# Start-up schedule of a macaron block in raw Bass: dispatch of the Vector engine's scale preparation

A Trainium2 kernel in raw Bass, reviewed for correctness before it was run.

## The reference

~~~python
import numpy as np
import jax
import jax.numpy as jnp
def _softmax(x, axis=-1):
    return jax.nn.softmax(x, axis=axis)
def _gelu(x):
    return jax.nn.gelu(x, approximate=True)
def _silu(x):
    return jax.nn.silu(x)
def _sigmoid(x):
    return jax.nn.sigmoid(x)
def _layernorm(x, axis=-1, eps=1e-05):
    m = jnp.mean(x, axis=axis, keepdims=True)
    v = jnp.var(x, axis=axis, keepdims=True)
    return (x - m) / jnp.sqrt(v + eps)
def _scatter_add(tgt, idx, src, axis=0):
    return tgt.at[idx].add(src)
def _segment_sum(src, seg, n):
    return jax.ops.segment_sum(src, seg, n)
kernel_name = 'mk_macaron_d1_jaxref_r8_9c7f76'
def setup_inputs(seed: int=0):
    np.random.seed(seed)
    _w = jnp.asarray
    def _L0_attn_setup():
        import jax, jax.numpy as jnp
        import numpy as np
        D = 128
        B = 4
        S = 512
        LN_EPS = 1e-05
        def _layer_norm(x, gamma, beta):
            mu = jnp.mean(x, axis=-1, keepdims=True)
            var = jnp.mean(jnp.square(x - mu), axis=-1, keepdims=True)
            return (x - mu) * jax.lax.rsqrt(var + LN_EPS) * gamma + beta
        key = jax.random.key(seed)
        ks = jax.random.split(key, 5)
        scale = 1.0 / np.sqrt(D)
        return {'hidden_states': jax.random.normal(ks[0], (B, S, D), dtype=jnp.float32), 'attention_mask': jnp.ones((B, S), dtype=jnp.int32), 'Wk': jax.random.normal(ks[1], (D, D), dtype=jnp.float32) * scale, 'bk': jnp.zeros((D,), dtype=jnp.float32), 'Wka': jax.random.normal(ks[2], (D, D), dtype=jnp.float32) * scale, 'bka': jnp.zeros((D,), dtype=jnp.float32), 'Wv': jax.random.normal(ks[3], (D, D), dtype=jnp.float32) * scale, 'bv': jnp.zeros((D,), dtype=jnp.float32), 'gamma': jnp.ones((D,), dtype=jnp.float32), 'beta': jnp.zeros((D,), dtype=jnp.float32)}
    _L0_attn_in = _L0_attn_setup()
    def _L0_ffn_setup():
        import jax, jax.numpy as jnp
        import numpy as np
        D_IN, D_HID = (128, 512)
        def _ternary(key, shape):
            return jax.random.randint(key, shape, -1, 2).astype(jnp.float32)
        def _tlin(x, w, s):
            return jnp.einsum('bsi,oi->bso', x, w) * s
        key = jax.random.key(seed)
        ks = jax.random.split(key, 12)
        inv = lambda fan: 1.0 / np.sqrt(fan).astype(np.float32)
        return {'x': jax.random.normal(ks[0], (4, 256, D_IN), dtype=jnp.float32), 'w1_w': _ternary(ks[1], (D_HID, D_IN)), 'w1_s': jax.random.uniform(ks[2], (D_HID,), dtype=jnp.float32) * inv(D_IN), 'w2_w': _ternary(ks[3], (D_HID, D_IN)), 'w2_s': jax.random.uniform(ks[4], (D_HID,), dtype=jnp.float32) * inv(D_IN), 'h1_w': _ternary(ks[5], (D_HID, D_HID)), 'h1_s': jax.random.uniform(ks[6], (D_HID,), dtype=jnp.float32) * inv(D_HID), 'h2_w': _ternary(ks[7], (D_HID, D_HID)), 'h2_s': jax.random.uniform(ks[8], (D_HID,), dtype=jnp.float32) * inv(D_HID), 'w3_w': _ternary(ks[9], (D_IN, D_HID)), 'w3_s': jax.random.uniform(ks[10], (D_IN,), dtype=jnp.float32) * inv(D_HID)}
    _L0_ffn_in = _L0_ffn_setup()
    _d = {'L0_attn_hidden_states': _L0_attn_in['hidden_states'], 'L0_attn_attention_mask': _L0_attn_in['attention_mask'], 'L0_attn_Wk': _L0_attn_in['Wk'], 'L0_attn_bk': _L0_attn_in['bk'], 'L0_attn_Wka': _L0_attn_in['Wka'], 'L0_attn_bka': _L0_attn_in['bka'], 'L0_attn_Wv': _L0_attn_in['Wv'], 'L0_attn_bv': _L0_attn_in['bv'], 'L0_attn_gamma': _L0_attn_in['gamma'], 'L0_attn_beta': _L0_attn_in['beta'], 'L0_ffn_w1_w': _L0_ffn_in['w1_w'], 'L0_ffn_w1_s': _L0_ffn_in['w1_s'], 'L0_ffn_w2_w': _L0_ffn_in['w2_w'], 'L0_ffn_w2_s': _L0_ffn_in['w2_s'], 'L0_ffn_h1_w': _L0_ffn_in['h1_w'], 'L0_ffn_h1_s': _L0_ffn_in['h1_s'], 'L0_ffn_h2_w': _L0_ffn_in['h2_w'], 'L0_ffn_h2_s': _L0_ffn_in['h2_s'], 'L0_ffn_w3_w': _L0_ffn_in['w3_w'], 'L0_ffn_w3_s': _L0_ffn_in['w3_s']}
    _x0 = _d['L0_attn_hidden_states']
    _d['L0_attn_hidden_states'] = jax.random.normal(jax.random.fold_in(jax.random.key(seed), 1), (16, 256, 128), dtype=_x0.dtype)
    del _x0
    return _d
def reference(L0_attn_hidden_states, L0_attn_attention_mask, L0_attn_Wk, L0_attn_bk, L0_attn_Wka, L0_attn_bka, L0_attn_Wv, L0_attn_bv, L0_attn_gamma, L0_attn_beta, L0_ffn_w1_w, L0_ffn_w1_s, L0_ffn_w2_w, L0_ffn_w2_s, L0_ffn_h1_w, L0_ffn_h1_s, L0_ffn_h2_w, L0_ffn_h2_s, L0_ffn_w3_w, L0_ffn_w3_s):
    def _L0_attn_ref(hidden_states, attention_mask, Wk, bk, Wka, bka, Wv, bv, gamma, beta):
        import jax, jax.numpy as jnp
        import numpy as np
        D = 128
        B = 4
        S = 512
        LN_EPS = 1e-05
        def _layer_norm(x, gamma, beta):
            mu = jnp.mean(x, axis=-1, keepdims=True)
            var = jnp.mean(jnp.square(x - mu), axis=-1, keepdims=True)
            return (x - mu) * jax.lax.rsqrt(var + LN_EPS) * gamma + beta
        h = _layer_norm(hidden_states, gamma, beta)
        d_model = h.shape[-1]
        keys = jnp.einsum('bsd,ed->bse', h, Wk) + bk
        values = jnp.einsum('bsd,ed->bse', h, Wv) + bv
        key_att = jnp.einsum('bsd,ed->bse', keys, Wka) + bka
        keys_weight = jnp.exp(key_att / jnp.sqrt(jnp.asarray(d_model, h.dtype)))
        keys_weight = keys_weight / jnp.cumsum(keys_weight, axis=1)
        pooled_keys = jnp.cumsum(keys_weight * keys, axis=1)
        return pooled_keys * values
    def _L0_ffn_ref(x, w1_w, w1_s, w2_w, w2_s, h1_w, h1_s, h2_w, h2_s, w3_w, w3_s):
        import jax, jax.numpy as jnp
        import numpy as np
        D_IN, D_HID = (128, 512)
        def _ternary(key, shape):
            return jax.random.randint(key, shape, -1, 2).astype(jnp.float32)
        def _tlin(x, w, s):
            return jnp.einsum('bsi,oi->bso', x, w) * s
        h = jax.nn.silu(_tlin(x, w1_w, w1_s)) * _tlin(x, w2_w, w2_s)
        h = jax.nn.gelu(_tlin(h, h1_w, h1_s), approximate=False)
        h = jax.nn.gelu(_tlin(h, h2_w, h2_s), approximate=False)
        return _tlin(h, w3_w, w3_s)
    x = L0_attn_hidden_states
    x = x + 0.5 * _L0_ffn_ref(_layernorm(x, axis=-1), L0_ffn_w1_w, L0_ffn_w1_s, L0_ffn_w2_w, L0_ffn_w2_s, L0_ffn_h1_w, L0_ffn_h1_s, L0_ffn_h2_w, L0_ffn_h2_s, L0_ffn_w3_w, L0_ffn_w3_s)
    x = x + _L0_attn_ref(_layernorm(x, axis=-1), L0_attn_attention_mask, L0_attn_Wk, L0_attn_bk, L0_attn_Wka, L0_attn_bka, L0_attn_Wv, L0_attn_bv, L0_attn_gamma, L0_attn_beta)
    x = x + 0.5 * _L0_ffn_ref(_layernorm(x, axis=-1), L0_ffn_w1_w, L0_ffn_w1_s, L0_ffn_w2_w, L0_ffn_w2_s, L0_ffn_h1_w, L0_ffn_h1_s, L0_ffn_h2_w, L0_ffn_h2_s, L0_ffn_w3_w, L0_ffn_w3_s)
    return x
_drawn_inputs = setup_inputs
def setup_inputs(seed=0):
    import zlib
    import numpy as np
    out = dict(_drawn_inputs(seed))
    spreads = {'L0_attn_bk': (0.0, 0.1),
     'L0_attn_bka': (0.0, 0.1),
     'L0_attn_bv': (0.0, 0.1),
     'L0_attn_gamma': (1.0, 0.2),
     'L0_attn_beta': (0.0, 0.1)}
    factors = {}
    for name, (base, spread) in spreads.items():
        noise = np.random.default_rng([zlib.crc32(name.encode()), seed]).standard_normal(out[name].shape)
        drawn = base * np.exp(spread * noise) if base else spread * noise
        out[name] = jnp.asarray(drawn.astype(out[name].dtype))
    for name, factor in factors.items():
        out[name] = (out[name] * factor).astype(out[name].dtype)
    return out
~~~

## The kernel before

This version deadlocked:

~~~text
DeadlockException: Deadlock detected!
simulate(): machine quiescent with 31 timeline(s) still parked — deadlock:
  core 0 I-119: parked on SemWait { wait: SyncWait { sync_type: semaphore, id: 147, ant_name: Some("s_hi1"), wait_mode: sem_ge_imm, wait_value: Some(1), wait_reg: None }, receive_overhead_ns: 35 }
  core 0 I-121: parked on DeviceAcquire { device: Engine { engine: Pool, component: WAIT_STAGE }, role: OTHER, parts: DeviceParts { mask: 65535, mode: 0 } }
  core 0 I-123: parked on DeviceAcquire { device: Engine { engine: Pool, component: WAIT_STAGE }, role: OTHER, parts: DeviceParts { mask: 65535, mode: 0 } }
  core 0 I-125: parked on DeviceAcquire { device: Engine { engine: Pool, component: WAIT_STAGE }, role: OTHER, parts: DeviceParts { mask: 65535, mode: 0 } }
  core 0 I-127: parked on DeviceAcquire { device: Engine { engine: Pool, component: WAIT_STAGE }, role: OTHER, parts: DeviceParts { mask: 65535, mode: 0 } }
  core 0 I-129: parked on DeviceAcquire { device: Engine { engine: Pool, component: WAIT_STAGE }, role: OTHER, parts: DeviceParts { mask: 65535, mode: 0 } }
  core 0 I-131: parked on DeviceAcquire { device: Engine { engine: Pool, component: WAIT_STAGE }, role: OTHER, parts: DeviceParts { mask: 65535, mode: 0 } }
  core 0 I-181: parked on DeviceAcquire { device: Engine { engine: PE, component: WAIT_STAGE }, role: OTHER, parts: DeviceParts { mask: 65535, mode: 0 } }
[cut]
~~~

~~~python
from contextlib import ExitStack
import concourse.bass as bass
from concourse import mybir
P = 128
F32 = mybir.dt.float32
F32R = mybir.dt.float32r
I32 = mybir.dt.int32
U16 = mybir.dt.uint16
ALU = mybir.AluOpType
ACT = mybir.ActivationFunctionType
AX_X = mybir.AxisListType.X
TOK = 512
SUB = TOK // P
ACT_Z = 2
EPS = 1e-5
WARM_UP = 10
VEC = {"s1": (0, 4), "s2": (4, 4), "sh1": (8, 4), "sh2": (12, 4), "s3": (16, 1),
       "gamma": (17, 1), "beta": (18, 1), "bk": (19, 1), "bka": (20, 1), "bv": (21, 1)}
NVEC = 22
START = {
    "PE": (
        "",
        "t p1.0 p1.1 p1.2 p1.3 flag:sum",
    ),
    "ACT": (
        "zwait z",
        "t hi:h1.0 hi:h1.1 tanh.0 bits:h2.0 tanh.1 high1.0 bits:h2.1 tanh.2 high1.1 bits:w3 tanh.3 high1.2 high1.3",
    ),
    "DVE": (
        "stats aggr veps scales bits:w1 norm",
        "bits:w2 t bits:h1.0 bits:h1.1 bits:h1.2 gate.0 bits:h1.3 up.0 gate.1 up.1 bits:h2.2 bits:h2.3 "
        "flag:raise gate.2 flag:copy up.2 gate.3 up.3 low1.3 stats aggr veps",
    ),
}
FIRST_STEP = {
    "PE": "p2a.0 p2a.1 p2b.0 p2b.1 p2.2 p2.3 t p1.0 p1.1 p3.0 p1.2 p3.1 p1.3 p3.2 p3.3",
    "ACT": "gelu2.0 high2.0 gelu2.1 high2.1 1:zwait 1:z gelu2.2 high2.2 t gelu2.3 tanh.0 high2.3 tanh.1 high1.0 "
           "gelu3.0 high1.1 tanh.2 high3.0 gelu3.1 tanh.3 high1.2 high3.1 high1.3 zwait gelu3.2 z high3.2 gelu3.3 "
           "high3.3",
    "DVE": "low2.0 1:norm low2.1 low2.2 t low2.3 gate.0 up.0 gate.1 up.1 low1.0 low1.1 gate.2 up.2 low3.0 gate.3 "
           "up.3 stats low1.2 low3.1 aggr low1.3 veps low3.2 norm low3.3",
}
ORDER = {
    "PE": (
        "p2.0 p2.1 t p2.2 p1.0 p1.1 p2.3 a:t p1.2 p4 p1.3 a:keys p3.0 p3.1 dt a:logits p3.2 p3.3",
        "t p2.0 p2.1 p1.0 p1.1 p4 p2.2 a:values p2.3 b:t dt p1.2 p1.3 a:dt p3.0 b:keys p3.1 p3.2 p3.3 "
        "b:logits",
        "p4 p2.0 p2.1 t p2.2 p1.0 dt b:values p1.1 p2.3 p1.2 b:dt p3.0 p1.3 p3.1 p3.2 p3.3",
        "p2.0 p2.1 t p2.2 p1.0 p2.3 p1.1 p1.2 p4 p3.0 p3.1 p1.3 p3.2 dt p3.3",
    ),
    "ACT": (
        "gelu2.0 t high2.0 gelu2.1 high2.1 a:zwait gelu2.2 tanh.0 a:z high2.2 tanh.1 gelu2.3 a:t tanh.2 "
        "high1.0 zwait high2.3 high1.1 z tanh.3 high1.2 p4 a:keys gelu3.0 high1.3 high3.0 gelu3.1 a:logits "
        "high3.1 gelu3.2 gelu3.3 high3.2 high3.3",
        "t b:zwait gelu2.0 gelu2.1 b:z high2.0 tanh.0 high2.1 gelu2.2 p4 tanh.1 high2.2 gelu2.3 high1.0 b:t "
        "high1.1 high2.3 tanh.2 tanh.3 b:keys gelu3.0 high1.2 gelu3.1 high3.0 high3.1 high1.3 gelu3.2 "
        "high3.2 zwait gelu3.3 high3.3 b:logits z",
        "gelu2.0 p4 high2.0 gelu2.1 t high2.1 tanh.0 gelu2.2 high2.2 tanh.1 gelu2.3 high1.0 high2.3 high1.1 "
        "tanh.2 gelu3.0 high3.0 tanh.3 gelu3.1 high3.1 high1.2 gelu3.2 high3.2 high1.3 gelu3.3 zwait "
        "high3.3 z",
        "gelu2.0 t gelu2.1 high2.0 high2.1 tanh.0 gelu2.2 high2.2 gelu2.3 high2.3 tanh.1 tanh.2 high1.0 "
        "gelu3.0 zwait high1.1 p4 high3.0 gelu3.1 tanh.3 high1.2 high3.1 gelu3.2 high1.3 high3.2 gelu3.3 z "
        "high3.3",
    ),
    "DVE": (
        "a:stats a:aggr a:veps t low2.0 a:norm stats low2.1 gate.0 up.0 aggr veps gate.1 low2.2 up.1 gate.2 "
        "low1.0 up.2 low2.3 low1.1 gate.3 up.3 low1.2 norm dt low3.0 low1.3 b:stats a:cumsum b:aggr b:veps "
        "low3.1 a:recip.0 low3.2 low3.3",
        "t a:recip.1 a:weight b:norm gate.0 low2.0 a:weight_keys up.0 low2.1 a:pool a:values gate.1 low2.2 "
        "up.1 dt low1.0 low1.1 low2.3 gate.2 up.2 gate.3 a:dt stats up.3 aggr veps low3.0 low3.1 low3.2 "
        "norm low1.2 low3.3 low1.3 b:cumsum b:recip.0",
        "b:recip.1 low2.0 t b:weight low2.1 b:weight_keys gate.0 b:pool dt up.0 gate.1 b:values low2.2 up.1 "
        "low2.3 low1.0 b:dt gate.2 stats up.2 gate.3 low3.0 low1.1 aggr up.3 veps low3.1 low1.2 low1.3 norm "
        "low3.2 low3.3",
        "stats t low2.0 aggr low2.1 gate.0 veps up.0 low2.2 low2.3 gate.1 norm up.1 low1.0 low1.1 gate.2 "
        "up.2 low3.0 gate.3 up.3 low1.2 low3.1 low1.3 dt low3.2 low3.3",
    ),
}
POOL_FIRST = 3
AHEAD = {"stats": 2, "aggr": 2, "veps": 2, "norm": 2, "zwait": 2, "z": 2, "t": 1, "p1": 1, "tanh": 1, "gate": 1,
         "up": 1, "high1": 1, "low1": 1, "p4": -1, "dt": -1}
def macaron_block(nc, x, w1t, w2t, h1t, h2t, w3t, wkt, wkat, wvt, vecs, out, seq):
    D = wkt.shape[0]
    ntok = x.shape[1] // D * P
    HID = w1t.shape[1]
    MC = HID // P
    NT = ntok // TOK
    NB = ntok // P
    SCALE = float(D) ** -0.5
    assert D == P and TOK % seq == 0
    with ExitStack() as ctx:
        def sb(name, shape, dt=F32):
            return ctx.enter_context(nc.sbuf_tensor(name, shape, dt))
        def bank(name):
            return ctx.enter_context(nc.psum_tensor(name, [P, TOK], F32))
        def sem(name):
            return ctx.enter_context(nc.semaphore(name))
        x_sb = sb("x_sb", [P, 2 * NB * D])
        vec = sb("vec", [P, NVEC])
        names = {"w1": (1, HID), "w2": (1, HID), "h1": (MC, HID), "h2": (MC, HID), "w3": (MC, D)}
        raw = {n: sb(f"raw_{n}", [P, k * m]) for n, (k, m) in names.items()}
        whi = {n: sb(f"hi_{n}", [P, k * m], F32R) for n, (k, m) in names.items()}
        wk = sb("wk", [P, D])
        wka = sb("wka", [P, D])
        wv = sb("wv", [P, D])
        ident = sb("ident", [P, P])
        ones = sb("ones", [P, seq])
        half = sb("half", [P, SUB])
        s1_half = sb("s1_half", [P, MC])
        s12_half = sb("s12_half", [P, MC])
        s3_half = sb("s3_half", [P, 1])
        bka_s = sb("bka_s", [P, 1])
        parts = [(n, k) for n in ("w1", "w2", "h1", "h2", "w3") for k in range(MC if n[0] == "h" else 1)]
        bits = sb("bits", [P, len(parts)])
        seen = sb("seen", [P, HID])
        inexact = sb("inexact", [P, 1])
        flag_i = sb("flag_i", [P, 1], I32)
        stats = sb("stats", [P, SUB, 6])
        mv = sb("mv", [P, SUB, 2])
        veps = sb("veps", [P, SUB])
        fence = sb("fence", [P, 1])
        primed = sb("primed", [P, 1])
        neg_mean = sb("neg_mean", [P, SUB])
        rstd = sb("rstd", [P, SUB])
        nmr = sb("nmr", [P, SUB])
        z = sb("z", [P, TOK])
        xn_first = sb("xn_first", [P, TOK])
        xn_hi = sb("xn_hi", [P, TOK], F32R)
        xn_lo = sb("xn_lo", [P, TOK], F32R)
        tanh_b = [sb(f"tanh_{i}", [P, TOK]) for i in range(2)]
        gate_b = [sb(f"gate_{i}", [P, TOK]) for i in range(2)]
        full1 = [sb(f"full1_{i}", [P, TOK]) for i in range(2)]
        full23 = [sb(f"full23_{i}", [P, TOK]) for i in range(2)]
        act_hi = {n: sb(f"act{n}_hi", [P, MC, TOK], F32R) for n in (1, 2, 3)}
        act_lo = {n: sb(f"act{n}_lo", [P, MC, TOK], F32R) for n in (1, 2, 3)}
        delta = sb("delta", [P, TOK])
        adelta = sb("adelta", [P, TOK])
        h_t = sb("h_t", [P, TOK])
        keys = sb("keys", [P, TOK])
        kw = sb("kw", [P, TOK])
        csum = sb("csum", [P, TOK])
        rcsum = sb("rcsum", [P, TOK])
        wgt = sb("wgt", [P, TOK])
        wgt_keys = sb("wgt_keys", [P, TOK])
        pooled = sb("pooled", [P, TOK])
        gate_ps = [bank(f"gate_ps{i}") for i in range(2)]
        up_ps = [bank(f"up_ps{i}") for i in range(2)]
        hid_ps = [bank(f"hid_ps{i}") for i in range(2)]
        y_ps = bank("y_ps")
        xt_ps = bank("xt_ps")
        s_x0, s_x1t, s_xr, s_vec, s_w1, s_w2, s_w3, s_watt, s_out = (
            sem(n) for n in ("s_x0", "s_x1t", "s_xr", "s_vec", "s_w1", "s_w2", "s_w3", "s_watt", "s_out"))
        s_h1 = [sem(f"s_h1_{k}") for k in range(MC)]
        s_h2 = [sem(f"s_h2_{k}") for k in range(MC)]
        s_const = sem("s_const")
        s_small = sem("s_small")
        s_whi = {n: sem(f"s_whi_{n}") for n in names}
        s_bits = sem("s_bits")
        s_inexact = sem("s_inexact")
        s_bn, s_mv, s_ve, s_pow, s_z, s_t = (sem(n) for n in ("s_bn", "s_mv", "s_ve", "s_pow", "s_z", "s_t"))
        s_nmr, s_za, s_t_half = sem("s_nmr"), sem("s_za"), sem("s_t_half")
        s_xhi, s_xlo = sem("s_xhi"), sem("s_xlo")
        s_fps = sem("s_fps")
        s_flag = sem("s_flag")
        s_p1, s_tanh, s_gate, s_full1 = (sem(n) for n in ("s_p1", "s_tanh", "s_gate", "s_full1"))
        s_p = {n: sem(f"s_p{n}") for n in (2, 3)}
        s_gelu = {n: sem(f"s_gelu{n}") for n in (2, 3)}
        s_hi = {n: sem(f"s_hi{n}") for n in (1, 2, 3)}
        s_lo = {n: sem(f"s_lo{n}") for n in (1, 2, 3)}
        s_p4, s_delta, s_dt, s_x1 = (sem(n) for n in ("s_p4", "s_delta", "s_dt", "s_x1"))
        s_ht, s_key, s_keysb, s_att, s_kw, s_val = (
            sem(n) for n in ("s_ht", "s_key", "s_keysb", "s_att", "s_kw", "s_val"))
        s_cs, s_rc, s_wg, s_wgk, s_pool, s_adelta, s_at, s_x2 = (
            sem(n) for n in ("s_cs", "s_rc", "s_wg", "s_wgk", "s_pool", "s_adelta", "s_at", "s_x2"))
        def act_z(t):
            return 1 if isinstance(t, int) and t == 0 else ACT_Z
        def loaded(n, k):
            return {"w1": s_w1, "w2": s_w2, "w3": s_w3, "h1": s_h1[k], "h2": s_h2[k]}[n]
        def part(of, n, k):
            return of[n][:, k * HID:(k + 1) * HID]
        def col(name, m=0):
            return vec[:, VEC[name][0] + m:VEC[name][0] + m + 1]
        def wblk(parts, name, k, m):
            n = names[name][1]
            return parts[name][:, k * n + m * P:k * n + (m + 1) * P]
        def xblk(t, j):
            return x_sb[:, bass.ds(t * TOK + j * P, P)]
        def gate_home(T, m):
            return y_ps if isinstance(T, int) and (T, m) == (0, 2) else gate_ps[m % 2]
        def up_home(T, m):
            return hid_ps[1] if isinstance(T, int) and (T, m) == (0, 2) else up_ps[m % 2]
        def low_halves(n, k):
            return part(raw, n, k).bitcast(U16).rearrange("p (c two) -> p c two", two=2)[:, :, 0]
        block = ctx.enter_context(nc.Block())
        @block.sync
        def _(eng):
            def xload(t0, t1, s):
                eng.dma_start(x_sb[:, t0 * TOK:t1 * TOK], x[:, t0 * TOK:t1 * TOK]).then_inc(s, 16)
            xload(0, 1, s_x0)
            eng.dma_start(raw["w2"][:, :], w2t).then_inc(s_w2, 16)
            for k in (0, 2):
                eng.dma_start(part(raw, "h1", k), h1t[:, k * HID:(k + 1) * HID]).then_inc(s_h1[k], 16)
            xload(1, 2, s_x1t)
            for k in range(MC):
                eng.dma_start(part(raw, "h2", k), h2t[:, k * HID:(k + 1) * HID]).then_inc(s_h2[k], 16)
            eng.dma_start(raw["w3"][:, :], w3t).then_inc(s_w3, 16)
            eng.wait_ge(s_h2[MC - 1], 16)
            eng.wait_ge(s_w3, 16)
            xload(2, NT, s_xr)
            for dst, src in ((wk, wkt), (wka, wkat), (wv, wvt)):
                eng.dma_start(dst[:, :], src).then_inc(s_watt, 16)
            with eng.Fori(0, NT) as t:
                eng.wait_ge(s_x1, t + (NT + 1))
                eng.dma_start(out[:, bass.ds(t * TOK, TOK)],
                              x_sb[:, bass.ds(t * TOK + NT * TOK, TOK)]).then_inc(s_out, 16)
            eng.wait_ge(s_out, 16 * NT)
        @block.gpsimd
        def _(eng):
            for s in (s_adelta, s_x2, s_wgk, s_za):
                eng.sem_inc(s, 1)
            eng.memset(ident[:, :], 0.0).then_inc(s_const, 1)
            eng.memset(ones[:, :], 1.0).then_inc(s_const, 1)
            eng.memset(half[:, :], -0.5).then_inc(s_const, 1)
            eng.wait_ge(s_const, 3)
            eng.affine_select(out=ident[:, :], in_=ident[:, :], compare_op=ALU.not_equal, fill=1.0,
                              base=0, pattern=[[-1, P]], channel_multiplier=1).then_inc(s_const, 1)
            def norm(n):
                eng.wait_ge(s_ve, n + 1)
                eng.wait_ge(s_za, n + 1)
                eng.tensor_tensor(rstd[:, :], veps[:, :], half[:, :], ALU.pow).then_inc(s_pow, 1)
                eng.wait_ge(s_pow, n + 1)
                eng.tensor_tensor(nmr[:, :], neg_mean[:, :], rstd[:, :], ALU.mult).then_inc(s_nmr, 1)
            def hi(n, k):
                eng.wait_ge(loaded(n, k), 16)
                eng.tensor_copy(part(whi, n, k), part(raw, n, k)).then_inc(s_whi[n], 1)
            def low1(m):
                eng.wait_ge(s_hi[1], m + 1)
                eng.tensor_tensor(act_lo[1][:, m, :], full1[m % 2][:, :], act_hi[1][:, m, :].bitcast(F32),
                                  ALU.subtract).then_inc(s_lo[1], 1)
            norm(0)
            hi("h1", 2)
            hi("h1", 3)
            hi("w1", 0)
            hi("w2", 0)
            hi("h2", 0)
            for m in range(POOL_FIRST):
                low1(m)
                hi("h2", m + 1)
            norm(1)
            hi("w3", 0)
            with eng.Fori(2, 3 * NT) as n:
                norm(n)
        GROUP, ATT = 3, 2
        FIRST = 2
        LOOPS = NT // ATT
        assert FIRST + GROUP * LOOPS + 2 == 2 * NT
        def schedule(engine, emit, start):
            def step(i, order, L):
                for item in order.split():
                    which, _, stage = item.rpartition(":")
                    stage, _, chunk = stage.partition(".")
                    chunk = int(chunk) if chunk else None
                    if which in ("hi", "bits", "flag"):
                        emit(which, chunk, stage, L)
                    elif which.isdigit():
                        emit(stage, chunk, int(which), L)
                    elif which and L is not None:
                        emit("att_" + stage, chunk, ATT * L + "ab".index(which), L)
                    elif not which:
                        t = i + AHEAD.get(stage, 0)
                        if not isinstance(t, int) or 0 <= t < 2 * NT:
                            emit(stage, chunk, t, L)
            eng, orders = {"PE": nc.tensor, "ACT": nc.scalar, "DVE": nc.vector}[engine], ORDER[engine]
            if start:
                step(-2, START[engine][0], None)
                step(-1, START[engine][1], None)
                return
            step(0, FIRST_STEP[engine], None)
            for i in range(1, FIRST):
                step(i, orders[GROUP], None)
            with eng.Fori(0, LOOPS) as L:
                for s in range(GROUP):
                    step(GROUP * L + (FIRST + s), orders[s], L)
            for i in range(2 * NT - 2, 2 * NT + 1):
                step(i, orders[GROUP], None)
        class Uses:
            def __init__(self, start, per_loop):
                self.n, self.per_loop, self.loop_base = start, per_loop, None
            def peek(self, L):
                if L is not None and self.loop_base is None:
                    self.loop_base = self.n
                if L is None and self.loop_base is not None:
                    assert self.n == self.loop_base + self.per_loop
                    self.n, self.loop_base = self.n + (LOOPS - 1) * self.per_loop, None
                return self.n if L is None else L * self.per_loop + self.n
            def next(self, L):
                n = self.peek(L)
                self.n += 1
                return n
        @block.tensor
        def _(eng):
            def products(ps, blocks, done, general, first=True, last=True):
                seq_ = []
                for name, k, m, hi, lo in blocks:
                    for a, ready in (hi, lo):
                        if general:
                            seq_.append((wblk(raw, name, k, m), a.bitcast(F32), ready))
                        else:
                            seq_.append((wblk(whi, name, k, m), a, ready))
                for n, (w, a, ready) in enumerate(seq_):
                    if ready is not None:
                        eng.wait_ge(*ready)
                    mm = eng.matmul(ps, w, a, start=(first and n == 0), stop=(last and n == len(seq_) - 1))
                if done is not None:
                    mm.then_inc(done, 1)
            def layer(n, T, k, wait):
                c = MC * T + k + 1
                return ((act_hi[n][:, k, :], (s_hi[n], c) if wait else None),
                        (act_lo[n][:, k, :], (s_lo[n], c) if wait else None))
            def transpose4(dst, src, done, js=range(SUB)):
                for j in js:
                    mm = eng.transpose(dst[:, j * P:(j + 1) * P], src[:, j * P:(j + 1) * P], ident[:, :])
                mm.then_inc(done, 1)
            def p1(T, m, general):
                c = MC * T + m
                if isinstance(T, int) and T == 1 and m == 0:
                    eng.wait_ge(s_whi["w1"], 1)
                    eng.wait_ge(s_whi["w2"], 1)
                if isinstance(T, int) and (T, m) == (1, 0):
                    eng.wait_ge(s_full1, 1)
                else:
                    eng.wait_ge(s_full1, c - 1)
                hi, lo = (xn_hi[:, :], (s_xhi, T + 1)), (xn_lo[:, :], (s_xlo, T + 1))
                if m > 0:
                    hi, lo = (hi[0], None), (lo[0], None)
                products(gate_ps[m % 2][:, :], [("w1", 0, m, hi, lo)], None, general)
                products(up_ps[m % 2][:, :], [("w2", 0, m, (hi[0], None), (lo[0], None))], s_p1, general)
            def p1_first(m):
                if m == 0:
                    eng.wait_ge(s_w1, 16)
                    eng.wait_ge(s_w2, 16)
                    eng.wait_ge(s_xhi, 1)
                    eng.wait_ge(s_xlo, 1)
                if m == 3:
                    eng.wait_ge(s_full1, 2)
                eng.matmul(gate_home(0, m)[:, :], wblk(raw, "w1", 0, m), xn_first[:, :], start=True, stop=True)
                eng.matmul(up_home(0, m)[:, :], wblk(raw, "w2", 0, m), xn_first[:, :], start=True,
                           stop=True).then_inc(s_p1, 1)
            def p23(n, T, m, general, ks=range(MC)):
                prev, w = (1, "h1") if n == 2 else (2, "h2")
                first, last = ks[0] == 0, ks[-1] == MC - 1
                if isinstance(T, int) and T == 0 and m == 0 and first:
                    eng.wait_ge(s_whi[w], MC)
                if isinstance(T, int) and (n, T, m) == (2, 0, 1) and first:
                    eng.wait_ge(s_full1, 3)
                if not first:
                    pass
                elif n == 2 and m < 2:
                    if not (isinstance(T, int) and T == 0):
                        eng.wait_ge(s_gelu[3], MC * T - MC + m + 3)
                elif n == 3 and m < 2:
                    eng.wait_ge(s_gelu[2], MC * T + m + 3)
                else:
                    eng.wait_ge(s_gelu[n], MC * T + m - 1)
                products(hid_ps[m % 2][:, :], [(w, k, m, *layer(prev, T, k, wait=(m == 0))) for k in ks],
                         s_p[n] if last else None, general, first, last)
            def flag_sum():
                eng.wait_ge(s_inexact, 1)
                eng.matmul(hid_ps[0][0:1, 0:1], inexact[:, 0:1], ones[:, 0:1], start=True, stop=True).then_inc(s_fps, 1)
            def stages(general, transposed, xt_reader):
                norms = Uses(transposed, GROUP + ATT)
                last = {"xt": xt_reader, "y": [(s_gate, 3)], "inside": False}
                def free(bank, reader):
                    for s, n in last[bank]:
                        eng.wait_ge(s, n)
                    last[bank] = [reader]
                def emit(stage, chunk, t, L):
                    if L is not None and not last["inside"]:
                        last.update(xt=[(s_xlo, GROUP * L + FIRST), (s_adelta, ATT * L + 1)],
                                    y=[(s_x1, GROUP * L + (FIRST - 1)), (s_x2, ATT * L + 1)], inside=True)
                    if L is None and last["inside"]:
                        last.update(xt=[(s_xlo, 2 * NT - 1), (s_adelta, NT + 1)],
                                    y=[(s_x1, 2 * NT - 3), (s_x2, NT + 1)], inside=False)
                    if stage == "flag":
                        flag_sum()
                    elif stage == "p1" and isinstance(t, int) and t == 0:
                        p1_first(chunk)
                    elif stage == "p1":
                        p1(t, chunk, general)
                    elif stage in ("p2a", "p2b"):
                        p23(2, t, chunk, general, range(0, 2) if stage == "p2a" else range(2, MC))
                    elif stage in ("p2", "p3"):
                        p23(int(stage[1]), t, chunk, general)
                    elif stage in ("t", "att_t"):
                        n = norms.next(L)
                        eng.wait_ge(s_z, n + 1)
                        eng.wait_ge(s_za, n + 2)
                        free("xt", (s_xlo if stage == "t" else s_ht, t + 1))
                        if isinstance(t, int) and t == 0:
                            transpose4(xt_ps, z, s_t, range(0, SUB // 2))
                            transpose4(y_ps, z, s_t_half, range(SUB // 2, SUB))
                        else:
                            transpose4(xt_ps, z, s_t)
                    elif stage == "p4":
                        if isinstance(t, int) and t == 0:
                            eng.wait_ge(s_whi["w3"], 1)
                        free("y", (s_delta, t + 1))
                        products(y_ps[:, :], [("w3", k, 0, *layer(3, t, k, wait=True)) for k in range(MC)],
                                 s_p4, general)
                    elif stage == "dt":
                        free("y", (s_x1, t + 1))
                        transpose4(y_ps, delta, s_dt)
                    elif stage == "att_keys":
                        free("xt", (s_keysb, t + 1))
                        eng.wait_ge(s_watt, 48)
                        eng.matmul(xt_ps[:, :], wk[:, :], h_t[:, :], start=True, stop=True).then_inc(s_key, 1)
                    elif stage == "att_logits":
                        free("xt", (s_kw, t + 1))
                        eng.matmul(xt_ps[:, :], wka[:, :], keys[:, :], start=True, stop=True).then_inc(s_att, 1)
                    elif stage == "att_values":
                        free("xt", (s_adelta, t + 2))
                        eng.matmul(xt_ps[:, :], wv[:, :], h_t[:, :], start=True, stop=True).then_inc(s_val, 1)
                    elif stage == "att_dt":
                        eng.wait_ge(s_adelta, t + 2)
                        free("y", (s_x2, t + 2))
                        transpose4(y_ps, adelta, s_at)
                return emit
            eng.wait_ge(s_const, 4)
            for _ in range(WARM_UP):
                eng.matmul(y_ps[0:1, 0:seq], ones[:, 0:1], ones[:, :], start=True, stop=True)
            schedule("PE", stages(False, 0, []), True)
            with eng.register("flag") as flag:
                eng.wait_ge(s_flag, 1)
                eng.reg_load(flag, flag_i[0:1, 0:1])
                with eng.If_eq(flag, 0):
                    schedule("PE", stages(False, 1, [(s_xhi, 1), (s_xlo, 1)]), False)
                with eng.Else():
                    schedule("PE", stages(True, 1, [(s_xhi, 1), (s_xlo, 1)]), False)
        @block.scalar
        def _(eng):
            eng.dma_start(raw["w1"][:, :], w1t).then_inc(s_w1, 16)
            eng.dma_start(vec[:, :], vecs).then_inc(s_vec, 16)
            for k in (1, 3):
                eng.dma_start(part(raw, "h1", k), h1t[:, k * HID:(k + 1) * HID]).then_inc(s_h1[k], 16)
            eng.wait_ge(s_const, 3)
            eng.activation(primed[:, :], half[:, 0:1], ACT.Gelu)
            def hi(n, k):
                eng.wait_ge(loaded(n, k), 16)
                eng.activation(part(whi, n, k), part(raw, n, k), ACT.Copy).then_inc(s_whi[n], 1)
            def tanh(T, m):
                c = MC * T + m
                if isinstance(T, int) and c == 0:
                    eng.wait_ge(s_small, 4)
                eng.wait_ge(s_p1, c + 1)
                if not (isinstance(T, int) and c < 2):
                    eng.wait_ge(s_gate, c - 1)
                eng.activation(tanh_b[m % 2][:, :], gate_home(T, m)[:, :], ACT.Tanh,
                               scale=s1_half[:, m:m + 1]).then_inc(s_tanh, 1)
            def high1(T, m):
                eng.wait_ge(s_full1, MC * T + m + 1)
                eng.activation(act_hi[1][:, m, :], full1[m % 2][:, :], ACT.Copy).then_inc(s_hi[1], 1)
            def gelu(n, T, m):
                eng.wait_ge(s_p[n], MC * T + m + 1)
                if n == 2 and m < 2:
                    if not (isinstance(T, int) and T == 0):
                        eng.wait_ge(s_lo[3], MC * T - MC + m + 3)
                elif n == 3 and m < 2:
                    eng.wait_ge(s_lo[2], MC * T + m + 3)
                else:
                    eng.wait_ge(s_lo[n], MC * T + m - 1)
                eng.activation(full23[m % 2][:, :], hid_ps[m % 2][:, :], ACT.Gelu,
                               scale=col("sh1" if n == 2 else "sh2", m)).then_inc(s_gelu[n], 1)
            def high23(n, T, m):
                eng.wait_ge(s_gelu[n], MC * T + m + 1)
                eng.activation(act_hi[n][:, m, :], full23[m % 2][:, :], ACT.Copy).then_inc(s_hi[n], 1)
            def or_bits(n, k):
                eng.wait_ge(loaded(n, k), 16)
                q = parts.index((n, k))
                eng.activation(seen[:, :], low_halves(n, k), ACT.Copy, accum_out=bits[:, q:q + 1]).then_inc(s_bits, 1)
            def z_blocks(t):
                for j in range(act_z(t)):
                    zz = eng.activation(z[:, j * P:(j + 1) * P], xblk(t, j), ACT.Identity, bias=nmr[:, j:j + 1],
                                        scale=rstd[:, j:j + 1])
                zz.then_inc(s_za, 1)
            norms, z_norms = Uses(0, GROUP + ATT), Uses(0, GROUP + ATT)
            def emit(stage, chunk, t, L):
                if stage == "hi":
                    hi(t, chunk or 0)
                elif stage == "bits":
                    or_bits(t, chunk or 0)
                elif stage == "tanh":
                    tanh(t, chunk)
                elif stage == "high1":
                    high1(t, chunk)
                elif stage in ("zwait", "att_zwait"):
                    n = z_norms.next(L)
                    eng.wait_ge(s_nmr, n + 1)
                    if not isinstance(n, int) or n > 0:
                        eng.wait_ge(s_t, n)
                elif stage in ("z", "att_z"):
                    z_blocks(t)
                elif stage in ("gelu2", "gelu3"):
                    gelu(int(stage[-1]), t, chunk)
                elif stage in ("high2", "high3"):
                    high23(int(stage[-1]), t, chunk)
                elif stage == "p4":
                    eng.wait_ge(s_p4, t + 1)
                    eng.activation(delta[:, :], y_ps[:, :], ACT.Copy, scale=s3_half[:, 0:1]).then_inc(s_delta, 1)
                elif stage == "t":
                    eng.wait_ge(s_t, norms.next(L) + 1)
                    if isinstance(t, int) and t == 0:
                        eng.activation(xn_first[:, 0:TOK // 2], xt_ps[:, 0:TOK // 2], ACT.Copy).then_inc(s_xhi, 1)
                    else:
                        eng.activation(xn_hi[:, :], xt_ps[:, :], ACT.Copy).then_inc(s_xhi, 1)
                elif stage == "att_t":
                    eng.wait_ge(s_t, norms.next(L) + 1)
                    eng.activation(h_t[:, :], xt_ps[:, :], ACT.Identity, bias=col("beta"),
                                   scale=col("gamma")).then_inc(s_ht, 1)
                elif stage == "att_keys":
                    eng.wait_ge(s_key, t + 1)
                    eng.wait_ge(s_wgk, t + 1)
                    eng.activation(keys[:, :], xt_ps[:, :], ACT.Identity, bias=col("bk")).then_inc(s_keysb, 1)
                elif stage == "att_logits":
                    eng.wait_ge(s_att, t + 1)
                    eng.activation(kw[:, :], xt_ps[:, :], ACT.Exp, bias=bka_s[:, 0:1],
                                   scale=SCALE).then_inc(s_kw, 1)
            schedule("ACT", emit, True)
            schedule("ACT", emit, False)
        @block.vector
        def _(eng):
            def scales():
                eng.wait_ge(s_vec, 16)
                eng.tensor_scalar(s1_half[:, :], vec[:, 0:MC], 0.5, None, ALU.mult).then_inc(s_small, 1)
                eng.tensor_scalar(s3_half[:, :], col("s3"), 0.5, None, ALU.mult).then_inc(s_small, 1)
                eng.tensor_scalar(bka_s[:, :], col("bka"), SCALE, None, ALU.mult).then_inc(s_small, 1)
                eng.wait_ge(s_small, 3)
                eng.tensor_tensor(s12_half[:, :], s1_half[:, :], vec[:, 4:4 + MC], ALU.mult).then_inc(s_small, 1)
            def or_bits(n, k):
                eng.wait_ge(loaded(n, k), 16)
                q = parts.index((n, k))
                eng.tensor_reduce(bits[:, q:q + 1], low_halves(n, k), AX_X, ALU.max).then_inc(s_bits, 1)
            def raise_flag():
                eng.wait_ge(s_bits, len(parts))
                eng.tensor_reduce(inexact[:, :], bits[:, :], AX_X, ALU.max).then_inc(s_inexact, 1)
            def copy_flag():
                eng.wait_ge(s_fps, 1)
                eng.tensor_copy(flag_i[0:1, :], hid_ps[0][0:1, 0:1]).then_inc(s_flag, 1)
            def norm_stats(t):
                for j in range(SUB):
                    eng.bn_stats(stats[:, j, :], xblk(t, j)).then_inc(s_bn, 1)
            def norm_aggr(n):
                eng.wait_ge(s_bn, SUB * n + SUB)
                eng.memset(fence[:, :], 0.0)
                for j in range(SUB):
                    eng.bn_aggr(mv[:, j, :], stats[:, j, :]).then_inc(s_mv, 1)
            def norm_veps(n, a, b):
                eng.wait_ge(s_mv, SUB * n + SUB)
                eng.tensor_scalar(neg_mean[:, :], mv[:, :, 0], -1.0, None, ALU.mult)
                eng.tensor_scalar(veps[:, :], mv[:, :, 1], a, b, ALU.mult, ALU.add).then_inc(s_ve, 1)
            def norm_apply(n, t):
                if isinstance(n, int) and n == 0:
                    eng.wait_ge(s_pow, 1)
                else:
                    eng.wait_ge(s_nmr, n + 1)
                    eng.wait_ge(s_t, n)
                for j in range(act_z(t), SUB):
                    zz = eng.tensor_scalar(z[:, j * P:(j + 1) * P], xblk(t, j), mv[:, j, 0:1], rstd[:, j:j + 1],
                                           ALU.subtract, ALU.mult)
                zz.then_inc(s_z, 1)
            def gate(T, m):
                c = MC * T + m
                eng.wait_ge(s_tanh, c + 1)
                if not (isinstance(T, int) and c < 2):
                    eng.wait_ge(s_full1, c - 1)
                eng.scalar_tensor_tensor(gate_b[m % 2][:, :], tanh_b[m % 2][:, :], 1.0, gate_home(T, m)[:, :],
                                         ALU.add, ALU.mult).then_inc(s_gate, 1)
            def up(T, m):
                c = MC * T + m
                eng.wait_ge(s_gate, c + 1)
                if not (isinstance(T, int) and c < 2):
                    eng.wait_ge(s_lo[1], c - 1)
                eng.scalar_tensor_tensor(full1[m % 2][:, :], up_home(T, m)[:, :], s12_half[:, m:m + 1],
                                         gate_b[m % 2][:, :], ALU.mult, ALU.mult).then_inc(s_full1, 1)
            def low(n, T, m):
                eng.wait_ge(s_hi[n], MC * T + m + 1)
                if n == 1 and isinstance(T, int) and T == 0:
                    eng.wait_ge(s_lo[1], POOL_FIRST)
                full = full1 if n == 1 else full23
                eng.tensor_tensor(act_lo[n][:, m, :], full[m % 2][:, :], act_hi[n][:, m, :].bitcast(F32),
                                  ALU.subtract).then_inc(s_lo[n], 1)
            def batches():
                return [slice(b * seq, (b + 1) * seq) for b in range(TOK // seq)]
            norms = {stage: Uses(0, GROUP + ATT) for stage in ("aggr", "veps", "norm")}
            x2_adds = Uses(0, ATT)
            def emit(stage, chunk, t, L):
                if stage == "bits":
                    or_bits(t, chunk or 0)
                elif stage == "flag":
                    (raise_flag if t == "raise" else copy_flag)()
                elif stage == "scales":
                    scales()
                elif stage == "stats":
                    if L is None and t == 0:
                        eng.wait_ge(s_x0, 16)
                    elif L is None and t == 1:
                        eng.wait_ge(s_x1t, 16)
                    elif L is None and t == 2:
                        eng.wait_ge(s_xr, 16)
                    elif L is not None:
                        eng.wait_ge(s_x2, x2_adds.peek(L) + 1)
                    elif t >= NT:
                        eng.wait_ge(s_x2, NT + 1)
                    norm_stats(t)
                elif stage == "att_stats":
                    eng.wait_ge(s_x1, t + 1)
                    norm_stats(t)
                elif stage in ("aggr", "att_aggr"):
                    norm_aggr(norms["aggr"].next(L))
                elif stage == "veps":
                    norm_veps(norms["veps"].next(L), 1.0, EPS)
                elif stage == "att_veps":
                    norm_veps(norms["veps"].next(L), 1.0 + EPS, EPS * EPS)
                elif stage in ("norm", "att_norm"):
                    norm_apply(norms["norm"].next(L), t)
                elif stage == "t" and isinstance(t, int) and t == 0:
                    eng.wait_ge(s_t_half, 1)
                    eng.tensor_copy(xn_first[:, TOK // 2:], y_ps[:, TOK // 2:]).then_inc(s_xlo, 1)
                elif stage == "t":
                    eng.wait_ge(s_xhi, t + 1)
                    eng.tensor_tensor(xn_lo[:, :], xt_ps[:, :], xn_hi[:, :].bitcast(F32),
                                      ALU.subtract).then_inc(s_xlo, 1)
                elif stage == "gate":
                    gate(t, chunk)
                elif stage == "up":
                    up(t, chunk)
                elif stage in ("low1", "low2", "low3"):
                    low(int(stage[-1]), t, chunk)
                elif stage == "dt":
                    eng.wait_ge(s_dt, t + 1)
                    xt = x_sb[:, bass.ds(t * TOK, TOK)]
                    eng.tensor_tensor(xt, xt, y_ps[:, :], ALU.add).then_inc(s_x1, 1)
                elif stage == "att_cumsum":
                    eng.wait_ge(s_kw, t + 1)
                    for b in batches():
                        cs = eng.tensor_tensor_scan(csum[:, b], ones[:, :], kw[:, b], 0.0, ALU.mult, ALU.add)
                    cs.then_inc(s_cs, 1)
                elif stage == "att_recip":
                    eng.wait_ge(s_cs, t + 1)
                    b = batches()[chunk]
                    eng.reciprocal(rcsum[:, b], csum[:, b]).then_inc(s_rc, 1)
                elif stage == "att_weight":
                    eng.wait_ge(s_rc, (t + 1) * (TOK // seq))
                    eng.tensor_tensor(wgt[:, :], kw[:, :], rcsum[:, :], ALU.mult).then_inc(s_wg, 1)
                elif stage == "att_weight_keys":
                    eng.wait_ge(s_wg, t + 1)
                    eng.tensor_tensor(wgt_keys[:, :], wgt[:, :], keys[:, :], ALU.mult).then_inc(s_wgk, 1)
                elif stage == "att_pool":
                    eng.wait_ge(s_wgk, t + 2)
                    for b in batches():
                        pl = eng.tensor_tensor_scan(pooled[:, b], ones[:, :], wgt_keys[:, b], 0.0,
                                                    ALU.mult, ALU.add)
                    pl.then_inc(s_pool, 1)
                elif stage == "att_values":
                    eng.wait_ge(s_pool, t + 1)
                    eng.wait_ge(s_x2, t + 1)
                    eng.wait_ge(s_val, t + 1)
                    eng.scalar_tensor_tensor(adelta[:, :], xt_ps[:, :], col("bv"), pooled[:, :],
                                             ALU.add, ALU.mult).then_inc(s_adelta, 1)
                elif stage == "att_dt":
                    x2_adds.next(L)
                    eng.wait_ge(s_at, t + 1)
                    eng.tensor_tensor(x_sb[:, bass.ds(t * TOK + NT * TOK, TOK)], x_sb[:, bass.ds(t * TOK, TOK)],
                                      y_ps[:, :], ALU.add).then_inc(s_x2, 1)
            schedule("DVE", emit, True)
            schedule("DVE", emit, False)
def kernel(**inputs):
    import numpy as _np
    import concourse.bacc as _bacc
    from concourse import mybir as _mybir
    from concourse.bass_utils import run_bass_kernel_spmd as _run
    def get(n):
        return _np.asarray(inputs[n])
    X = get("L0_attn_hidden_states")
    nb, seq, D = X.shape
    def blocks(a):
        return _np.ascontiguousarray(a.reshape(-1, P, a.shape[1]).transpose(1, 0, 2).reshape(P, -1))
    arrays = {"x": blocks(X.reshape(nb * seq, D))}
    for n, src in (("w1t", "L0_ffn_w1_w"), ("w2t", "L0_ffn_w2_w"), ("h1t", "L0_ffn_h1_w"), ("h2t", "L0_ffn_h2_w"),
                   ("w3t", "L0_ffn_w3_w"), ("wkt", "L0_attn_Wk"), ("wkat", "L0_attn_Wka"), ("wvt", "L0_attn_Wv")):
        arrays[n] = blocks(get(src).T)
    cols = [get(f"L0_ffn_{n}_s").reshape(-1, P).T for n in ("w1", "w2", "h1", "h2", "w3")]
    cols += [get(f"L0_attn_{n}").reshape(1, P).T for n in ("gamma", "beta", "bk", "bka", "bv")]
    arrays["vecs"] = _np.ascontiguousarray(_np.concatenate(cols, axis=1))
    nc = _bacc.Bacc("TRN2", target_bir_lowering=False, num_devices=1)
    args = [nc.dram_tensor(n, a.shape, _mybir.dt.from_np(a.dtype), kind="ExternalInput").ap()
            for n, a in arrays.items()]
    out = nc.dram_tensor("out", arrays["x"].shape, F32, kind="ExternalOutput").ap()
    macaron_block(nc, *args, out, seq)
    r = _run(nc, [arrays], core_ids=[0])
    return r.results[0]["out"].reshape(P, -1, D).transpose(1, 0, 2).reshape(nb, seq, D)
~~~

## The change

The kernel runs FFN, cumulative attention and FFN over eight 512-token tiles on five hand-synchronised engines, with the orders of PE, ACT and DVE written as strings of stage names. The previous version deadlocked in start-up because the token that prepares the halved scale vectors was treated as a tile stage with a negative tile number and so was never emitted. The change writes it as `vec:scales`, adds `vec` to the prefixes that are emitted unconditionally, and has the Vector engine's emitter call `scales()` for it.

~~~diff
--- before.py
+++ after.py
@@ -26,9 +26,9 @@
         "zwait z",
         "t hi:h1.0 hi:h1.1 tanh.0 bits:h2.0 tanh.1 high1.0 bits:h2.1 tanh.2 high1.1 bits:w3 tanh.3 high1.2 high1.3",
     ),
     "DVE": (
-        "stats aggr veps scales bits:w1 norm",
+        "stats aggr veps vec:scales bits:w1 norm",
         "bits:w2 t bits:h1.0 bits:h1.1 bits:h1.2 gate.0 bits:h1.3 up.0 gate.1 up.1 bits:h2.2 bits:h2.3 "
         "flag:raise gate.2 flag:copy up.2 gate.3 up.3 low1.3 stats aggr veps",
     ),
 }
@@ -259,9 +259,9 @@
                 for item in order.split():
                     which, _, stage = item.rpartition(":")
                     stage, _, chunk = stage.partition(".")
                     chunk = int(chunk) if chunk else None
-                    if which in ("hi", "bits", "flag"):
+                    if which in ("hi", "bits", "flag", "vec"):
                         emit(which, chunk, stage, L)
                     elif which.isdigit():
                         emit(stage, chunk, int(which), L)
                     elif which and L is not None:
@@ -596,9 +596,9 @@
                 if stage == "bits":
                     or_bits(t, chunk or 0)
                 elif stage == "flag":
                     (raise_flag if t == "raise" else copy_flag)()
-                elif stage == "scales":
+                elif stage == "vec":
                     scales()
                 elif stage == "stats":
                     if L is None and t == 0:
                         eng.wait_ge(s_x0, 16)
~~~

## The check

The check is the build for the chip, then a run in the instruction-level simulator with its race detector on. The run must end, and the outputs must be finite and agree with the reference within bounds. The ways it can end:

A. it passes
B. a data race: two accesses to the same memory (SBUF, PSUM or DRAM) that nothing orders, a PSUM bank conflict among them
C. a semaphore race: a wait that different increments can meet, or an increment or clear that is not ordered with a wait and can change what the wait sees
D. deadlock or hang: instructions wait on each other for ever, whether the build finds the cycle, the simulator stops, or the run times out
E. NaN or inf turns up in an output or on the way
F. wrong values: finite, but they differ from the reference by more than the check allows
G. a read of memory that was never written or still holds another tile's data, or an access out of bounds
H. the build refuses the kernel: no space, an operand or instruction that the hardware rules do not allow, or a check of the builder such as low-precision accumulation
I. the chip stops the program with an error

## The review, before the run

**The change.** Before, `scales` had no prefix and `AHEAD.get` gave 0, so in `step(-2, ...)` its tile was -2 and `0 <= t < 2 * NT` dropped it. `s_small` stayed at 0, and ACT's `eng.wait_ge(s_small, 4)` in `tanh` never passed. No `tanh` meant no `up`, no `high1` and no `s_hi1`, which is where Pool was parked. Now `rpartition(":")` gives `vec` and `scales`, the emit is unconditional, and `stage == "vec"` calls `scales()`. That gives 3+1 increments of `s_small`. DVE reads `s12_half` in `up.0` only after `s_tanh`, which follows ACT's `s_small` wait. ACT's reads of `vec`, `s3_half` and `bka_s` are covered by the same wait.

**Start-up beyond the old stall.** This part had never run, so it needs the closest tracing.
- `s_bits`: DVE gives w1, w2, h1.0-3, h2.2 and h2.3 (8). ACT gives h2.0, h2.1 and w3 (3). That is 11 = `len(parts)`. ACT reaches `bits:w3` after `high1.1`, which needs only `up.1`, and that precedes `flag:raise`.
- `flag:copy` needs PE's `flag:sum` after `p1.3`, which needs `s_full1` 2. `hid_ps[0]` is reused only after `s_flag`.
- Pool `low1(0..2)` gives `s_lo1` 1 to 3. DVE `low1.3` waits for `POOL_FIRST` first, so the increments are ordered. `up.2` and `up.3` need 1 and 2.
- Borrowed banks: `y_ps` is written by `p1_first(2)` after `s_xlo`, and `p4(0)` waits `(s_gate, 3)`. `hid_ps[1]` is read by `up.2`, and `p2a.1` waits `s_full1` 3.
- `p1(1,0)` waits `s_full1` 1. This is enough because m=2 of tile 0 used other banks. `p1(1,1)` waits 4.
- `z` for tile 1: ACT rewrites columns 0-255 after `s_t` 1. DVE rewrites 256-511 after its own earlier `s_t_half` wait.
- `neg_mean`: `norm_apply(0)` waits only `s_pow`. However, `veps(1)` follows the `s_t_half` wait, which implies `s_za` 2 and hence `s_nmr` 1.
- `s_whi["h1"]` gets 2 from ACT and 2 from Pool, and PE waits for all 4.

**FIRST_STEP and step 1.** No wait cycle was found. For example, `high2.3` follows `tanh.0(1)`, which needs `p1.0(1)`, issued before `p3.0`. `zwait` for tile 2 needs `veps(2)`, which precedes `low3.2`. `p2a` and `p2b` hold two groups open, but in separate banks.

**Loop.** Norm numbers agree: DVE and ACT's `z_norms` enter with 4 uses, PE and ACT's `norms` with 3, and each adds 5 per trip. PE's last transpose is n=23, waiting `s_z` 24 and `s_za` 25.
- The loop-entry wait `(s_xlo, GROUP * L + FIRST)` is one low for `xt_ps`. PE's preceding `p1.0` already waited `T + 1` (3 at L=0), so it is safe.
- In `p1.0 p2.3`, `act_hi[1]` could be overwritten early, but every ACT order puts `high1.0` after `gelu2.3`, which waits for `p2.3`.
- `y_ps` alternates through `s_delta`, `s_x1` and `s_x2` with matching counts. After the loop, 13 and 9 are right.
- `h_t`, `keys`, `kw` and `adelta` reuse is guarded by PE order, `s_wgk` and `s_x2`.
- `stats` of tiles 8 and up follows all earlier `att_dt` adds through `x2_adds.peek(L) + 1`.
- Output waits `t + (NT+1)` cover final `s_x1` values 9 to 16.

**Numerics.** SiLU through tanh with `s1*s2/2` is right. The folded double layer norm `v(1+e)+e²` is right. `bka` is scaled before Exp, and the scans run per 256-token batch.

**Least trusted.** ACT's `or_bits`, a strided uint16 Copy with `accum_out` and `then_inc(s_bits, 1)`, and the PE register branch both lie past the old stall. They built, but the earlier run gives no evidence that they execute cleanly.

A 79%, B 7%, C 3%, D 4%, E 1%, F 3%, G 2%, H 1%, I 0%

Forecast: A

## The result

The version failed with a data race.

~~~text
RaceCondition: Single-core race (core 0)
WRITE(seen) without proper synchronization with prior op WRITE(seen) which is Activation instruction #11, but this WRITE is only synchronized with Activation instructions through #10.
Prior Instruction I-2391 : ACT Activation wait:S[s_h2_0]>=16 out=[dt.float32@seen_set:[[512, 128], [1, 512]], dt.float32@bits_set+6:[[11, 128], [1, 1]]] in=[dt.uint16@raw_h2_set:[[4096, 128], [2, 512]], 0, 1, 0] func=ActivationFunctionType.Copy  update:S[s_bits]++1
Current Instruction I-2397 : ACT Activation wait:S[s_h2_1]>=16 out=[dt.float32@seen_set:[[512, 128], [1, 512]], dt.float32@bits_set+7:[[11, 128], [1, 1]]] in=[dt.uint16@raw_h2_set+1024:[[4096, 128], [2, 512]], 0, 1, 0] func=ActivationFunctionType.Copy  update:S[s_bits]++1
~~~

## The repair

A later version passed the same check. Against the failing version:

~~~diff
--- before.py
+++ after.py
@@ -112,7 +112,7 @@
         bka_s = sb("bka_s", [P, 1])
         parts = [(n, k) for n in ("w1", "w2", "h1", "h2", "w3") for k in range(MC if n[0] == "h" else 1)]
         bits = sb("bits", [P, len(parts)])
-        seen = sb("seen", [P, HID])
+        seen = {(n, k): sb(f"seen_{n}_{k}", [P, HID]) for n, k in (("h2", 0), ("h2", 1), ("w3", 0))}
         inexact = sb("inexact", [P, 1])
         flag_i = sb("flag_i", [P, 1], I32)
         stats = sb("stats", [P, SUB, 6])
@@ -476,7 +476,7 @@
             def or_bits(n, k):
                 eng.wait_ge(loaded(n, k), 16)
                 q = parts.index((n, k))
-                eng.activation(seen[:, :], low_halves(n, k), ACT.Copy, accum_out=bits[:, q:q + 1]).then_inc(s_bits, 1)
+                eng.activation(seen[n, k][:, :], low_halves(n, k), ACT.Copy, accum_out=bits[:, q:q + 1]).then_inc(s_bits, 1)
             def z_blocks(t):
                 for j in range(act_z(t)):
                     zz = eng.activation(z[:, j * P:(j + 1) * P], xblk(t, j), ACT.Identity, bias=nmr[:, j:j + 1],
~~~

## Which parts matter

Each of these was run through the same check:

- only the part of the repair at lines 479 to 479 (from `eng.activation(seen[:, :], low_halves(n, k), ACT.Copy, accum_out=bits[`) of the failing version: was refused by the build ("ValueError: Slice must be None, int, slice, DynSlice, or RuntimeValue /   line 276, in schedule: step(-1, START[engine][1], None) /   line 264, in step: emit(which, chunk, stage, L)")

## Why

**The fault.** All three ACT calls of `or_bits` write their elementwise result to one scratch tensor:

`eng.activation(seen[:, :], low_halves(n, k), ACT.Copy, accum_out=bits[:, q:q + 1]).then_inc(s_bits, 1)`

The only wait in that function is `eng.wait_ge(loaded(n, k), 16)`, which concerns the weight DMA. Nothing waits for the previous write of `seen` to finish. The two instructions the tool names are `bits:h2.0` and `bits:h2.1`: their inputs are `raw_h2` at offset 0 and +1024, their outputs are the same 512 columns of `seen`, and their `bits` columns are 6 and 7. The `bits` columns are disjoint, so only `seen` collides.

**The numbers in the message.** Count ACT's instructions from one, leaving out separate waits. Four `dma_start` calls are 1 to 4 and the `primed` activation is 5. The single `z` block of tile 0 is 6, `t` is 7, `hi:h1.0` and `hi:h1.1` are 8 and 9, `tanh.0` is 10, and `bits:h2.0` is 11.

Next come `tanh.1`, `high1.0` and `bits:h2.1`. The newest ACT completion that ACT can infer there comes through `high1.0`, which waits `s_full1` 1. That is raised by `up.0`, which waits `s_gate` 1, raised by `gate.0`, which waits `s_tanh` 1, raised by `tanh.0`. So ACT knows of its own work through #10, while the earlier write is #11. This is the message exactly.

The increment of `s_bits` does not help. Its only waiter is DVE's `raise_flag`, which asks for `len(parts)`, all eleven, and so comes after every one of these writes.

By the same count, `bits:w3` has the same gap. `high1.1` before it proves ACT only through `tanh.1` (#12), and `bits:h2.1` is #14. That second report is not run.

**Why it showed now.** The `or_bits` line is not in the change. In the version before, `tanh.0` could not pass its `s_small` wait, and it stands before the first `bits` item in ACT's order. The edit cleared that stall, and the run reached code that the stalled run had not executed.

**The repair.** It allocates one `seen` per ACT part, `("h2", 0), ("h2", 1), ("w3", 0)`, and indexes it as `seen[n, k]`. These are the only three parts that ACT reduces, and each is reduced once, so no `seen` tensor is written twice. The overlapping write is gone, so this is more than a silenced report. Since no line reads `seen`, though, the repair changes no value that anything uses.

The two edits form one repair. The use line alone was refused with "ValueError: Slice must be None, int, slice, DynSlice, or RuntimeValue", because `seen` was still a tensor. The allocation line alone is not shown run; by the code, `seen[:, :]` would then index a dict with slices.

A semaphore private to ACT's `or_bits`, waited on before each reuse, should also order the writes; not run. Waiting on `s_bits` by count would be poor, because DVE increments it too.

## On a chip

Probably only the checker objects: no line reads `seen`, each accumulator result goes to its own column of `bits`, and so the order of the two writes cannot reach the output through `seen`. This rests on the code; the Trainium skill's PSUM page also says ScalarE's queue is strict FIFO, but nothing shown measures two overlapping ScalarE writes on a chip.

## The review in hindsight

The review handled these instructions by their counts and by whether ACT reaches them: "ACT gives h2.0, h2.1 and w3 (3). That is 11 = `len(parts)`." That checks the waiter on DVE and assumes that ACT's three calls are independent of each other. `seen`, the one destination whose bytes they share, appears nowhere in the review.

It did name "ACT's `or_bits`" as least trusted, but for whether a strided uint16 Copy with `accum_out` would execute cleanly, not for its destination. B got 7%.

The code held the warning. `seen` is allocated once, `START["ACT"]` lists three `bits` items, and `or_bits` waits only on a DMA. Elsewhere the kernel waits on an engine's own results, as in `eng.wait_ge(s_pow, n + 1)` on Pool and `eng.wait_ge(s_small, 3)` on DVE. Asking what ACT has seen complete by `bits:h2.1`, and following `s_full1` back to `tanh.0`, gives a position just before `bits:h2.0`.

The tracing of the `scales` dispatch was correct: the run got past the `tanh` stall.

## What to carry to other kernels

In hand-synchronised code, list every output of an instruction, including the throw-away destination beside an accumulator output, and treat a second write to it on the same engine as needing an order (TensorE's matmuls apart, which complete in program order, except that two from different row tiles of one tiling mode into one PSUM bank and quadrant need an order too). To test that order, follow the waits before the second write back to the newest instruction of the same engine that they prove finished; if it lies before the first write, those waits do not order the two. When a change clears a deadlock, review the code behind the old stall as if it were new, since the stalled run did not reach it.
